# A change to a kernel

A Trainium2 kernel in raw Bass. Each change is traced through the code before it is run; then its result is given, and at the end why.

## The kernel

This version passes the check below. Parts that the changes do not touch are left out, as marked.

~~~python
from contextlib import ExitStack
import numpy as np
import concourse.bass as bass
from concourse import mybir
F32 = mybir.dt.float32
# ... lines 6 to 11 stand in the diff
P = 128
NB = 8
S = 512
NT = 4
D = 256
H = 16
DH = 64
NN = NB * NT
EPS = 1e-5
NEG = -1.0e30
CAUSAL = [0, 128, 384, 768, 1280]
# ... lines 23 to 36 left out
class Counts:
# ... lines 38 to 40 left out
        self.idle, self.over, self.count, self.landed = {True: [], False: []}, set(), {}, []
# ... lines 42 to 49 left out
    def did(self, name, *key):
        step = 16 if name[:2] in ("d_", "i_") else 1
        if not self.real:
            if name not in self.sem:
                self.begin(name)
            i = self.sem[name][0]
            self.count[i] += step
            assert key not in self.value[name], (name, key)
            self.value[name][key] = self.count[i]
        return self.sem[name][1], step
    def mark(self):
        self.landed.append([(name, *list(v)[-1]) for name, v in self.value.items() if name[:2] in ("d_", "i_")])
    def retire(self):
        for name in list(self.sem):
            if name not in self.over:
                self.over.add(name)
                self.idle[name[:2] == "i_"].append(self.sem[name])
# ... lines 67 to 69 left out
    def wait_ge(self, *conds):
        if not self.c.real:
            return
        want = {}
        flat = list(conds)
        while flat:
            x = flat.pop(0)
            if isinstance(x, list):
                flat = x + flat
            elif x is not None:
                i, sem = self.c.sem[x[0]]
                v = self.c.value[x[0]][x[1:]]
                if v > max(self.seen.get(i, 0), want.get(i, (0, 0))[0]):
                    want[i] = (v, sem)
        for i, (v, sem) in want.items():
            self.e.wait_ge(sem, v)
            self.seen[i] = v
class Cell:
    def __init__(self, ap, *over):
        self.ap, self.over = ap, list(over)
class Use:
    def __init__(self, i, cell):
        self.i, self.ap, self.room = i, cell.ap, cell.over
class Ring:
    def __init__(self, cells):
        self.cells = [c if isinstance(c, Cell) else Cell(c) for c in cells]
        self.n, self.taken = 0, {}
    def take(self, key, *over):
        if key not in self.taken:
            i = self.n % len(self.cells)
            self.n += 1
            self.taken[key] = Use(i, self.cells[i])
            self.cells[i].over = list(over)
        return self.taken[key]
    def of(self, key):
        return self.taken[key] if key in self.taken else Use(0, self.cells[0])
class Arena:
    def __init__(self, nc, start, end):
        self.nc, self.start, self.pos, self.end = nc, start, start, end
    def __call__(self, name, shape, dt=F32):
        size = int(np.prod(shape[1:])) * mybir.dt.size(dt)
        at = (self.pos + 31) // 32 * 32
# ... lines 112 to 123 left out
def at(name, *key):
    return (name, *key)
def merge(*streams):
    done, out = [0] * len(streams), []
# ... lines 128 to 137 left out
def weave(*streams):
    done = [0] * len(streams)
    total = max(n for _, n in streams)
    for k in range(1, total + 1):
        out = []
        for i, (g, n) in enumerate(streams):
            while done[i] < n * k // total:
                done[i] += 1
                out += next(g, [])
        yield out
    rest = [x for g, _ in streams for part in g for x in part]
    if rest:
        yield rest
def cols(t):
# ... lines 152 to 161 stand in the diff
    yield [("turn_x", b, 0)]
    yield [("turn_x", b, 1)]
    yield [("keys", b)]
    yield [("vals", b)]
def head_steps(b):
    yield [("turn_h", b, 0)]
    yield [("turn_h", b, 1)]
    yield [("lat", b)]
    def front(t):
        yield [("q2", b, t)]
        yield [("kv2", b, t)]
    def middle(t):
        for u in range(4):
            yield [("hs", b, t, u)]
        yield [("hs_soft", b, t)]
        yield [("hs_sum", b, t)]
        for u in range(4):
            yield [("hv", b, t, u)]
        yield [("hv_end", b, t)]
    def back(t):
        yield [("turn_o", b, t)]
        yield []
        yield [("x1", b, t)]
    for i in range(NT + 2):
        parts = []
        if i >= 2:
            parts.append((back(i - 2), 3))
        if i < NT:
            parts.append((front(i), 2))
        if 1 <= i <= NT:
            parts.append((middle(i - 1), 11))
# ... lines 193 to 262 stand in the diff
    k.order1, k.tail1 = order_one()
# ... lines 264 to 275 stand in the diff
    k.awq = sb("w_awq", [P, 2, D])
    k.bq = sb("w_bq", [P, D])
    k.wd = sb("w_wd", [P, 2, DH])
    k.bd = sb("w_bd", [DH, 1])
    k.wup = sb("w_wup", [DH + 1, 512])
    k.wout = sb("w_wout", [P, 2, D])
    k.bout = sb("w_bout", [P, D])
    k.tmpA = sb("prod", [P, 3072])
# ... lines 284 to 307 stand in the diff
    k.hT = sb("hT", [P, 2, S])
    k.latT = sb("latT", [DH + 1, S])
    k.qs = Ring([sb(f"qs{i}", [P, D]) for i in range(3)])
    k.kvs = Ring([sb(f"kvs{i}", [P, 2, D]) for i in range(3)])
    k.sc = Ring([sb(f"sc{i}", [P, D]) for i in range(2)])
# ... lines 313 to 316 left out
    k.ob.cells[0].over = [at("nvwo_mm", 0)]
    k.ob.cells[1].over = [at("d_zx", 0), at("d_ze", 0)]
# ... lines 319 to 322 left out
        cell.over = [at("wn1", 0), at("wn1", 1)]
    for step, *key in k.order1 + k.tail1:
        if step in ("hs", "hv"):
# ... lines 326 to 330 left out
    k.rS = Ring([k.ps[:, i, :] for i in (0, 1, 2, 3)])
    k.rM = Ring([k.ps[:, i, :] for i in (4, 7)])
    k.acc = [k.ps[:, i, :] for i in (5, 6)]
def ln_tiles(sb, tag, n):
    return [dict(st=sb(f"{tag}st{i}", [P, NT, 6]), mv=sb(f"{tag}mv{i}", [P, NT, 2]),
                 ve=sb(f"{tag}ve{i}", [P, NT]), rs=sb(f"{tag}rs{i}", [P, NT])) for i in range(n)]
def sync_one(k, sp, w):
    ins, did = k.ins, k.c.did
    xv = ins["x"].rearrange("b (t p) d -> b p t d", p=P)
    wkv = ins["cond_wkv"].rearrange("(c p) n -> p c n", p=P)
    nvc = ins["cond"][1:2, :].rearrange("a d -> d a")
    def once(name, dst, src):
        sp.dma_start(dst, src).then_inc(*did("d_" + name, 0))
    once("ident", cols(k.ident), ins["c_ident"])
# ... lines 345 to 351 stand in the diff
    for j in range(2):
        sp.dma_start(k.nv[DH * j:DH * j + DH, :], nvc).then_inc(*did("d_nv", j))
    once("wo", cols(k.wo), ins["cond_wo"].rearrange("(c p) n -> p c n", p=P))
    once("gout", cols(k.gout), ins["g_out"])
    once("awq", cols(k.awq), ins["attn_wq"].rearrange("(c p) n -> p c n", p=P))
    once("bq", cols(k.bq), row(ins["attn_bq"]))
    once("wd", cols(k.wd), ins["attn_wdown"].rearrange("(c p) n -> p c n", p=P))
    once("bdn", cols(k.bd), ins["attn_bdown"].rearrange("(n o) -> n o", o=1))
    sp.dma_start(k.wup[0:DH, :], ins["attn_wup"]).then_inc(*did("d_wup", 0))
    sp.dma_start(k.wup[DH:DH + 1, :], ins["attn_bup"].rearrange("(o n) -> o n", o=1)).then_inc(*did("d_wup", 1))
    once("wout", cols(k.wout), ins["attn_wout"].rearrange("(c p) n -> p c n", p=P))
    once("bout", cols(k.bout), row(ins["attn_bout"]))
    sync_one_steps(k, sp, w, k.order1)
def sync_one_steps(k, sp, w, order):
    ins, did = k.ins, k.c.did
    xv = ins["x"].rearrange("b (t p) d -> b p t d", p=P)
    for step, *key in order:
        if step == "keys":
            b = key[0]
            if b + 1 < NB:
                w.wait_ge(at("turn_x", b, 0), at("turn_x", b, 1))
# ... lines 373 to 379 stand in the diff
            for name, d in (("d_zx", k.xsd), ("d_ze", k.xed)):
                sp.dma_start(d.rearrange("(n p) d -> p n d", p=P), z.broadcast_to([P, d.shape[0] // P, D])).then_inc(*did(name, 0))
        elif step == "turn_o":
            b, t = key
            x = k.xr.of((b, t))
            w.wait_ge(x.room)
            sp.dma_start(x.ap[:, :], ins["x"][b, t * P:(t + 1) * P, :]).then_inc(*did(f"d_xr{t % 2}", b, t))
        elif step == "x1":
            b, t = key
            w.wait_ge(at("x1", b, t))
            sp.dma_start(k.x1d[b * NT + t], k.xr.of((b, t)).ap[:, :]).then_inc(*did(f"d_x1_{t % 2}", b, t))
def tensor_one(k, pe, w, order):
    did, ident = k.c.did, k.ident
    for step, *key in order:
        if step == "turn_x":
            b, c = key
            m = k.rM.take(("turn_x", b, c), at("xnT", b, c))
            w.wait_ge(at("d_ident", 0), m.room)
            for t in range(NT):
                w.wait_ge(at("norm_x", b, t))
                i = pe.transpose(m.ap[:, t * P:(t + 1) * P], k.xin[:, t, c * P:(c + 1) * P], ident[:, :])
            i.then_inc(*did("turn_x", b, c))
        elif step == "keys":
# ... lines 403 to 411 stand in the diff
            m = k.rM.take(("vals", b), at("vcp", b), at("snl", b))
            xn = k.xnT.of(b)
            w.wait_ge(at("xnT", b, 0), at("xnT", b, 1), at("d_wv", 0), at("wnull", 0), at("wnull", 1), m.room)
            for t in range(NT):
                for c in range(2):
# ... lines 417 to 423 stand in the diff
        elif step == "fold_value":
            m = k.rM.take(("fold",), at("nvwo", 0))
            w.wait_ge(at("nvb", 15), at("d_wo", 0), m.room)
            for c in range(8):
                i = pe.matmul(m.ap[0:H, 0:D], k.nvb[:, c, :], k.wo[:, c, :], start=(c == 0), stop=(c == 7))
# ... lines 429 to 465 stand in the diff
                    pt = k.ptb.of((b, 2 * p + j))
# ... lines 467 to 476 stand in the diff
            w.wait_ge(at("oc", b, p), at("d_wo", 0))
            if p == 0 and b:
                w.wait_ge([at("norm_o", b - 1, t) for t in range(NT)])
            for t in range(NT):
                i = pe.matmul(k.acc[t // 2][:, t % 2 * D:(t % 2 + 1) * D], o.ap[:, t * P:(t + 1) * P], k.wo[:, p, :],
                              start=(p == 0 and t % 2 == 0), stop=False, skip_group_check=True)
            i.then_inc(*did("wo", b, p))
        elif step == "pn_turn":
            b = key[0]
            m = k.rM.take(("pn", b), at("pnT", b))
# ... lines 487 to 493 stand in the diff
            w.wait_ge(at("pnT", b), at("nvwo", 0))
            for j in range(2):
                i = pe.matmul(k.acc[u][:, j * D:(j + 1) * D], k.pnT[:, (2 * u + j) * P:(2 * u + j + 1) * P], k.nvwo[:, :],
                              start=False, stop=True, skip_group_check=True)
            i.then_inc(*did("null", b, u))
        elif step == "turn_h":
            b, c = key
            m = k.rM.take(("turn_h", b, c), at("hT", b, c))
            w.wait_ge([at("norm_o", b, t) for t in range(NT)], m.room)
            for t in range(NT):
                i = pe.transpose(m.ap[:, t * P:(t + 1) * P], k.hn[:, t, c * P:(c + 1) * P], ident[:, :])
# ... lines 505 to 540 left out
def vector_one(k, dv, w, order):
    did = k.c.did
    rM, rS = k.rM, k.rS
    for step, *key in order:
# ... lines 545 to 550 left out
        elif step == "fold_key":
            w.wait_ge(at("d_wq", 0), at("d_nk", 0))
            for c in range(2):
                t3 = k.tmpA[:, c * 1024:(c + 1) * 1024].rearrange("p (h d) -> p h d", h=H)
                q3 = k.wq[:, c, :].rearrange("p (h d) -> p h d", h=H)
                dv.tensor_tensor(t3, q3, k.nk[:, :].unsqueeze(1).broadcast_to([P, H, DH]), ALU.mult).then_inc(*did("wn0", c))
                w.wait_ge(at("wn0", c))
                dv.tensor_reduce(k.wnull[:, c, :], t3, AX, ALU.add).then_inc(*did("wn1", c))
                w.wait_ge(at("wn1", c))
                dv.tensor_scalar(k.wnull[:, c, :], k.wnull[:, c, :], 0.125, None, ALU.mult).then_inc(*did("wnull", c))
        elif step == "fold_value":
            dv.memset(k.nvb, 0.0).then_inc(*did("nvb0", 0))
            w.wait_ge(at("nvb0", 0), at("d_nv", 0), at("d_nv", 1))
            for c in range(8):
                for j in range(2):
                    dv.tensor_copy(k.nvb[DH * j:DH * j + DH, c, 2 * c + j:2 * c + j + 1],
                                   k.nv[DH * j:DH * j + DH, :]).then_inc(*did("nvb", 2 * c + j))
            w.wait_ge(at("nvwo_mm", 0))
# ... lines 569 to 614 stand in the diff
                w.wait_ge(at("null", b - 1, 1))
            dv.tensor_copy(k.pnT[:, :], rM.of(("pn", b)).ap[0:H, :]).then_inc(*did("pnT", b))
        elif step == "null":
            b, u = key
            w.wait_ge(at("null", b, u))
            if b:
                w.wait_ge([at("norm_o", b - 1, 2 * u + j) for j in range(2)])
            ln_stats(k, dv, w, "lno", key, k.lno[u], [k.acc[u][:, 0:D], k.acc[u][:, D:2 * D]])
        elif step == "norm_o":
# ... lines 624 to 628 left out
            for j in range(2):
                dv.tensor_scalar(k.hn[:, 2 * u + j, :], k.acc[u][:, j * D:(j + 1) * D], n["mv"][:, j, 0:1], n["rs"][:, j:j + 1],
                                 ALU.subtract, ALU.mult).then_inc(*did("norm_o", b, 2 * u + j))
        elif step == "q2":
# ... lines 633 to 635 left out
            dv.tensor_tensor(q.ap[:, :], rM.of(("q2", b, t)).ap[:, 0:D], k.bq[:, :], ALU.add).then_inc(*did("q2b", b, t))
        elif step in ("hs", "hv"):
# ... lines 638 to 642 left out
        elif step == "hs_soft":
# ... lines 644 to 650 left out
            dv.tensor_tensor(s3, s3, sm.ap[:, 0, :].unsqueeze(2).broadcast_to([P, H, H]), ALU.subtract).then_inc(*did("hs_d", b, t))
        elif step == "hs_sum":
# ... lines 653 to 655 left out
            dv.tensor_reduce(sm.ap[:, 1, :], heads(s.ap[:, :]), AX, ALU.add).then_inc(*did("hs_s", b, t))
            w.wait_ge(at("hs_s", b, t))
            dv.reciprocal(sm.ap[:, 2, :], sm.ap[:, 1, :]).then_inc(*did("hs_c", b, t))
        elif step == "hv_end":
# ... lines 660 to 663 left out
            dv.tensor_tensor(o3, o3, sm.ap[:, 2, :].unsqueeze(2).broadcast_to([P, H, 16]), ALU.mult).then_inc(*did("hv_n", b, t))
        elif step == "x1":
# ... lines 666 to 668 left out
            dv.tensor_tensor(x.ap[:, :], rM.of(("x1", b, t)).ap[:, 0:D], x.ap[:, :], ALU.add).then_inc(*did("x1", b, t))
def ln_stats(k, dv, w, tag, key, n, srcs):
    did = k.c.did
# ... lines 672 to 677 left out
    dv.tensor_scalar(n["ve"][:, 0:len(srcs)], n["mv"][:, 0:len(srcs), 1], EPS, None, ALU.add).then_inc(*did(tag + "_ve", *key))
# ... lines 679 to 682 left out
def product(k, e, w, step, b, t, u):
# ... lines 684 to 694 left out
    e.tensor_tensor(out, one, two, ALU.mult).then_inc(*k.c.did(*product_done(step, b, t, u)))
def product_sum(k, dv, w, step, b, t, u):
# ... lines 697 to 704 left out
    dv.tensor_reduce(heads(dst.ap[:, :])[:, 4 * u:4 * u + 4, :], src, AX, ALU.add).then_inc(*k.c.did(step + "_r", b, t, u))
# ... lines 706 to 711 left out
def scalar_one(k, ac, w, order):
    did = k.c.did
    rM, rS = k.rM, k.rS
    for step, *key in order:
        if step == "turn_x":
            b, c = key
            xn = k.xnT.take(b, at("kmm", b), at("vmm", b), at("qmm", b, 7))
            w.wait_ge(at("turn_x", b, c), at("d_gin", 0), xn.room)
            ac.activation(xn.ap[:, c, :], rM.of(("turn_x", b, c)).ap, ACT.Identity, scale=k.gin[:, c:c + 1]).then_inc(*did("xnT", b, c))
        elif step == "norm_x":
            b, n = key[0], k.lnx[0]
            w.wait_ge(at("lnx_nm", b))
            for t in range(NT):
                ac.activation(k.xin[:, t, :], k.xin[:, t, :], ACT.Identity, bias=k.nmr[:, t:t + 1],
# ... lines 726 to 767 stand in the diff
            i = ac.activation(pt.ap[:, KEYCOL[kt]:KEYCOL[kt] + n], m.ap[:, 0:n], ACT.Copy)
            if lot == 1:
                i = ac.activation(pt.ap[:, KEYCOL[3]:KEYCOL[4]], m.ap[:, n:n + P], ACT.Copy)
            i.then_inc(*did("ptc", b, h, lot))
        elif step == "turn_h":
# ... lines 773 to 776 left out
            ac.activation(k.hT[:, c, :], rM.of(("turn_h", b, c)).ap, ACT.Identity, scale=k.gout[:, c:c + 1]).then_inc(*did("hT", b, c))
        elif step == "lat":
# ... lines 779 to 782 left out
            ac.activation(k.latT[0:DH, :], rM.of(("lat", b)).ap[0:DH, :], ACT.Identity, bias=k.bd[:, :]).then_inc(*did("latT", b))
        elif step == "kv2":
# ... lines 785 to 788 left out
            ac.activation(heads(kv.ap[:, 0, :]), m4[:, :, 0, :], ACT.Copy).then_inc(*did("kv2c", b, t, 0))
            ac.activation(kv.ap[:, 1, :].rearrange("p (d g) -> p g d", g=H), m4[:, :, 1, :], ACT.Copy).then_inc(*did("kv2c", b, t, 1))
        elif step == "hs_soft":
# ... lines 792 to 794 left out
            ac.activation(s.ap[:, :], s.ap[:, :], ACT.Exp, scale=0.25).then_inc(*did("hs_e", b, t))
        elif step == "turn_o":
# ... lines 797 to 799 left out
            ac.activation(ot.ap[:, :, :], rM.of(("turn_o", b, t)).ap[:, 0:D].rearrange("p (c k) -> p c k", c=2),
                          ACT.Copy).then_inc(*did("oT", b, t))
def gpsimd_one(k, po, w, order):
    did = k.c.did
    for step, *key in order:
        if step == "causal":
            g = key[0]
            w.wait_ge(at(f"d_bias{g}", NT - 1))
            for t in range(NT):
                d = k.bias[:, 2 * g:2 * g + 2, CAUSAL[t] + P * t:CAUSAL[t + 1]]
                po.affine_select(out=d, in_=d, compare_op=ALU.is_ge, fill=NEG, base=0, pattern=[[0, 2], [-1, P]],
                                 channel_multiplier=1).then_inc(*did("causal", g, t))
        elif step == "ln_x":
            n = k.lnx[0]
            w.wait_ge(at("lnx_ve", *key), at("mhalf", 0))
            po.tensor_tensor(n["rs"][:, 0:NT], n["ve"][:, 0:NT], k.mhalf[:, 0:NT], ALU.pow).then_inc(*did("lnx_rs", *key))
            w.wait_ge(at("minus", 0))
            po.tensor_tensor(k.nmr[:, :], n["mv"][:, :, 0], k.minus[:, :], ALU.mult).then_inc(*did("lnx_ne", *key))
            w.wait_ge(at("lnx_rs", *key), at("lnx_ne", *key))
            po.tensor_tensor(k.nmr[:, :], k.nmr[:, :], n["rs"][:, 0:NT], ALU.mult).then_inc(*did("lnx_nm", *key))
        elif step == "null":
            n = k.lno[key[1]]
            w.wait_ge(at("lno_ve", *key), at("mhalf", 0))
            po.tensor_tensor(n["rs"][:, 0:2], n["ve"][:, 0:2], k.mhalf[:, 0:2], ALU.pow).then_inc(*did("lno_rs", *key))
        elif step == "clear":
            po.memset(k.obs[1][:, :], 0.0).then_inc(*did("zero", 0))
        elif step in ("hs", "hv"):
# ... lines 827 to 829 left out
        elif step == "turn_o":
# ... lines 831 to 833 left out
            po.tensor_tensor(x.ap[:, :], x.ap[:, :], k.bout[:, :], ALU.add).then_inc(*did("xb", b, t))
# ... lines 835 to 867 left out
    sb, low = Arena(nc, k.split, k.hi), Arena(nc, k.base + 17 * 1024, k.split)
# ... lines 869 to 875 left out
    k.before = sb("ew_before", [P, E8, E8])
# ... lines 877 to 925 left out
    did = k.c.did
# ... lines 927 to 952 left out
def tensor_two(k, pe, w, order):
    did, ident = k.c.did, k.ident
# ... lines 955 to 1064 left out
    did, z = k.c.did, k.slots[tag]
# ... lines 1066 to 1093 left out
    did, z, ns = k.c.did, k.slots[tag], n + 7
# ... lines 1095 to 1114 left out
    did = k.c.did
# ... lines 1116 to 1122 left out
        elif step in ("r_soft", "r_rank", "r_cnt", "r_oh"):
# ... lines 1124 to 1177 left out
    did = k.c.did
# ... lines 1179 to 1215 left out
    did, ins = k.c.did, k.ins
# ... lines 1217 to 1330 left out
        for kt in range(NT + 1):
# ... lines 1332 to 1370 left out
def setup_three(k, nc, ins):
    sb = Arena(nc, k.end2, k.hi)
# ... lines 1373 to 1380 left out
    k.part = Ring(parts)
    k.part.cells[0].over = [at(f"d_kone{i}", 3) for i in range(8)]
# ... lines 1383 to 1389 left out
        k.va.cells[i].over = [at("m_va1", i)]
    k.mmx = Ring([sb(f"m_mx{i}", [P, NT, H]) for i in range(2)])
    k.mhl = sb("m_mhl", [4, 2, S], F32R)
    k.pt = Ring([sb(f"m_pt{i}", [P, G4, S]) for i in range(2)])
    k.of = sb("m_of", [P, S])
    k.rc = sb("m_rc", [P, NT, G4])
# ... lines 1396 to 1401 left out
    half = 4 * G4 * S * 4
# ... lines 1403 to 1410 left out
    did = k.c.did
# ... lines 1412 to 1461 left out
def tensor_three(k, pe, w, order):
    did, ident = k.c.did, k.ident
    for step, *key in order:
# ... lines 1465 to 1501 left out
        elif step == "m_st":
            b, g, kt, j = key
# ... lines 1504 to 1507 left out
        elif step == "m_av":
            b, g, kt = key
# ... lines 1510 to 1540 left out
    did = k.c.did
# ... lines 1542 to 1610 left out
def scalar_three(k, ac, w, order):
    did, ins = k.c.did, k.ins
    for step, *key in order:
# ... lines 1614 to 1630 left out
        elif step == "m_st":
            b, g, kt, j = key
# ... lines 1633 to 1653 left out
    did = k.c.did
# ... lines 1655 to 1683 left out
            po.tensor_tensor(n["rs"][:, 0:1], n["ve"][:, 0:1], k.mhalf[:, 0:1], ALU.pow).then_inc(*did("lnm_rs", b, t))
# ... lines 1685 to 1710 left out
    sb = Spaces(*k.spare)
# ... lines 1712 to 1745 left out
    did = k.c.did
# ... lines 1747 to 1775 left out
def tensor_four(k, pe, w, order):
    did, ident = k.c.did, k.ident
# ... lines 1778 to 1848 left out
    did = k.c.did
# ... lines 1850 to 1893 left out
                dv.scalar_tensor_tensor(k.hxr[:, z, :], k.x2[:, z, :], n["rs"][:, i:i + 1], k.hxr[:, z, :],
                                        ALU.mult, ALU.add).then_inc(*did("h_res", b, i))
def gating(k, dv, w, g):
    did = k.c.did
# ... lines 1898 to 1912 left out
    dv.tensor_tensor(xl, xl, qwide(1), ALU.subtract).then_inc(*did("hg_sub", g))
    w.wait_ge(at("hg_exp", g))
    dv.tensor_reduce(col(2), gl, AX, ALU.add)
    dv.tensor_reduce(quad(3), xl, AX, ALU.add).then_inc(*did("hg_add", g))
    w.wait_ge(at("hg_add", g))
    dv.reciprocal(col(4), col(2))
    dv.reciprocal(quad(5), quad(3)).then_inc(*did("hg_rec", g))
    w.wait_ge(at("hg_rec", g))
    dv.tensor_tensor(gl, gl, wide(4), ALU.mult)
    dv.tensor_tensor(xl, xl, qwide(5), ALU.mult).then_inc(*did("hg_p", g))
# ... lines 1923 to 1929 left out
    for i in range(G):
        dv.tensor_tensor(s_[:, 9:13, :, i].rearrange("p j t -> p t j"), quad(7),
                         k.hbefore[:, i, 0:G].unsqueeze(1).broadcast_to([P, n, G]), ALU.mult).then_inc(*did("hg_cnt", g, i))
    for i in range(G):
        w.wait_ge(at("hg_cnt", g, i))
        dv.tensor_reduce(s_[:, 8, :, i], s_[:, 9:13, :, i].rearrange("p j t -> p t j"), AX, ALU.add).then_inc(*did("hg_num", g, i))
# ... lines 1936 to 1938 left out
    dv.tensor_tensor(quad(7), quad(7), quad(8), ALU.mult).then_inc(*did("hg_w", g, 1))
    w.wait_ge(at("hg_w", g, 1))
    dv.tensor_tensor(quad(7), quad(7), wide(6), ALU.mult).then_inc(*did("hg_w", g, 2))
    dv.tensor_tensor(quad(3), xl[:, :, :, 0], xl[:, :, :, 1], ALU.is_ge).then_inc(*did("hg_ge", g))
    w.wait_ge(at("hg_w", g, 2), at("hg_topx", g))
    dv.tensor_tensor(quad(7), quad(7), quad(1), ALU.mult).then_inc(*did("hg_w", g, 3))
    w.wait_ge(at("hg_w", g, 3), at("hg_ge", g))
    dv.tensor_tensor(pairs[:, :, :, 0], quad(7), quad(3), ALU.mult).then_inc(*did("hg_w", g, 4))
    w.wait_ge(at("hg_w", g, 4))
    dv.tensor_tensor(pairs[:, :, :, 1], quad(7), pairs[:, :, :, 0], ALU.subtract).then_inc(*did("hg_out", g))
def scalar_four(k, ac, w, order):
    did, ins = k.c.did, k.ins
    def load(name, i, dst, src):
        ac.dma_start(dst, src).then_inc(*did("d_" + name, i))
    for step, *key in order:
# ... lines 1954 to 1967 left out
        elif step == "h_turn":
            b = key[0]
            xt = k.hxT.take(b, at("h_lg", b))
            for c in range(2):
                w.wait_ge(at("h_tr", b, c), xt.room)
                ac.activation(xt.ap[:, c, :], k.hA.of(("turn", b, c)).ap, ACT.Copy).then_inc(*did("h_xT", b, c))
        elif step == "h_score":
# ... lines 1975 to 1977 left out
            ac.activation(l.ap[:, :], k.hH.of(("score", b)).ap[0:12, :], ACT.Identity, bias=k.bgx[:, 0:1]).then_inc(*did("h_lgT", b))
        elif step == "h_gate":
# ... lines 1980 to 1982 left out
            ac.activation(l, l, ACT.Exp).then_inc(*did("hg_exp", g))
        elif step == "h_expert":
            j = key[0]
            if j < NS_H:
                t = k.hsT.take(j, at("h_h", j))
                w.wait_ge(at("h_sT_t", j), t.room)
                ac.activation(t.ap[:, :, :], k.hA.of(("e", j)).ap[:, 0:D].rearrange("p (c k) -> p c k", c=2), ACT.Copy).then_inc(*did("h_sT", j))
# ... lines 1990 to 1994 left out
        elif step == "h_collect":
# ... lines 1996 to 1998 left out
            ac.activation(g.ap[:, :], k.ident[:, :], ACT.Copy, scale=k.gsum[:, n:n + 1]).then_inc(*did("h_dg", n))
def gpsimd_four(k, po, w, order):
    did = k.c.did
    for step, *key in order:
# ... lines 2003 to 2012 left out
        elif step == "h_norm":
# ... lines 2014 to 2016 left out
            po.tensor_tensor(n["rs"][:, 0:NT], n["ve"][:, 0:NT], k.mhalf[:, 0:NT], ALU.pow).then_inc(*did("lnh_rs", b))
# ... lines 2018 to 2020 left out
        self.nc, self.ins, self.out = nc, ins, out
# ... lines 2022 to 2029 left out
        sb = Arena(nc, self.lo, self.hi)
        self.ident = sb("ident", [P, P])
# ... lines 2032 to 2043 left out
def row(v):
# ... lines 2045 to 2057 left out
def tensor_program(k, pe, w, part):
# ... lines 2059 to 2063 left out
    elif part == 2:
        tensor_two(k, pe, w, k.order2)
    elif part == 3:
        tensor_three(k, pe, w, k.order3)
    else:
# ... lines 2069 to 2080 stand in the diff
        for x in k.tail:
            (vector_one if x[0] in ONE else vector_two)(k, dv, w, [x])
    elif part == 2:
        vector_two(k, dv, w, k.order2)
    elif part == 3:
# ... lines 2086 to 2125 left out
        for part in range(PARTS):
# ... lines 2127 to 2148 left out
    before = np.tril(np.ones((8, 8), np.float32), -1)
# ... lines 2150 to 2187 left out
    ins = {k: nc.dram_tensor("in_" + k, v.shape, mybir.dt.from_np(v.dtype), kind="ExternalInput").ap()
           for k, v in arrays.items()}
# ... lines 2190 to 2193 left out
~~~

## The check

Each version is built for the chip and then run in the instruction-level simulator with its race detector on. The run must end, and the outputs must be finite and agree with the reference within bounds. A version can fail by a data race, a semaphore race, a deadlock, NaN or inf, wrong values, a read of memory that it has not written, or a refusal by the build. The simulator fills memory that was never written with NaN and refuses most reads of bytes that still belong to an earlier tile. The race detector takes semaphore waits and drains, with what follows from them, as order. Queue order serves between TensorE's matmuls and transposes, except in the row-tile case below; on another engine it does not order a compute instruction's write after an earlier compute instruction's read, whatever the distance. It also counts as data races, when nothing orders them, two engines on one PSUM bank and 32-partition quadrant, reads included; two matmuls from different row tiles of one tiling mode into one bank and quadrant; and two Pool instructions in which different Q7 cores both read or both write the same 16 partitions, the cores being counted from each operand's start partition. A wait on an engine's compute instruction covers its earlier compute instructions. Most reads of SBUF or PSUM bytes last written under another tensor's name are refused, padding included.

## Change 1, to the kernel above

~~~diff
--- before.py
+++ after.py
@@ -6,6 +6,7 @@
 F32R = mybir.dt.float32r
 I32 = mybir.dt.int32
 U8 = mybir.dt.uint8
+BF16 = mybir.dt.bfloat16
 ALU = mybir.AluOpType
 ACT = mybir.ActivationFunctionType
 AX = mybir.AxisListType.X
@@ -152,10 +153,12 @@
     return t[tuple(slice(None) for _ in t.shape)]
 def heads(ap, d=16):
     return ap.rearrange("p (h d) -> p h d", d=d)
-SEG = [1156, 898, 514, 0]
-ALL = [(1155, 1284), (898, 1155), (513, 898), (0, 513)]
-def nulls(row):
-    return row.rearrange("p (a b) -> p a b", a=2)[:, :, 512:514]
+SEG = [0, 130, 386, 772]
+ALL = [(0, 129), (129, 386), (386, 771), (771, 1284)]
+def nulls(rows):
+    return rows.rearrange("p j (a b) -> p j a b", a=2)[:, :, :, 128:130]
+def of_pair(ap, p):
+    return ap[:, :, 2 * p:2 * p + 2].rearrange("p (a b) j -> p j a b", a=2)
 def pre_steps(b):
     yield [("ln_x", b)]
     yield [("norm_x", b)]
@@ -193,70 +196,50 @@
         yield from weave(*parts)
 def order_one():
     out = [("ln_x", 0), ("norm_x", 0), ("fold_key",), ("turn_x", 0, 0), ("turn_x", 0, 1), ("keys", 0), ("vals", 0),
-           ("fold_value",), ("queries", 0, 0), ("queries", 0, 1)]
-    last = NB * H
-    def unit(n):
-        return n // H, n % H
-    def score(n):
-        if n < last:
-            for t in range(NT):
-                yield [("score", *unit(n), t)] + ([("soft", *unit(n))] if t == NT - 1 else [])
-    def turn(n):
-        if 0 <= n < last:
-            for lot in range(3):
-                yield [("turn_p", *unit(n), lot)]
-    def step(n):
-        sc, pt = score(n), turn(n - 3)
-        x = []
-        if n < H // 2:
-            x.append(("causal", n))
-        x += next(sc, [])
-        if n % 2 == 1 and n >= 5 and n - 4 < last:
-            b, h = unit(n - 4)
-            x.append(("values", b, h // 2))
-        yield x
-        yield next(sc, []) + next(pt, [])
-        x = []
-        if n % 2 == 0 and n + 4 < last:
-            b, h = unit(n + 4)
-            x.append(("queries", b, h // 2))
-        yield x
-        x = []
-        if 1 <= n <= last:
-            x.append(("normal", *unit(n - 1)))
-        yield x + next(sc, []) + next(pt, [])
-        x = next(sc, [])
-        if n % 2 == 0 and n >= 6 and n - 5 < last:
-            b, h = unit(n - 5)
-            x.append(("project", b, h // 2))
-            if h == H - 1:
-                yield x + [("pn_turn", b)]
-                yield [("null", b, 0)]
-                yield [("null", b, 1)]
-                yield [("norm_o", b, 0)]
-                yield [("norm_o", b, 1)]
-                x = []
-        yield x
-        yield [y for part in sc for y in part] + [y for part in pt for y in part]
+           ("fold_value",), ("queries", 0, 0)]
+    half = H // 2
+    last = NB * half
+    def step(m):
+        new, old, done = m < last, 1 <= m <= last, 2 <= m <= last + 1
+        n, o, d = [(x // half, x % half) for x in (m, m - 1, m - 2)]
+        score = lambda t: [("score", *n, t)] if new else []
+        soft = lambda t: [("soft", *n, t)] if new else []
+        turn = lambda *lots: [("turn_p", o[0], 2 * o[1] + j, lot) for j, lot in lots] if old else []
+        yield ([("causal", m)] if m < half else []) + score(0)
+        yield turn((0, 0), (0, 1)) + ([("nulls", *n)] if new else []) + soft(0)
+        x = ([("normal", *o)] if old else []) + ([("divide", *d)] if done else [])
+        yield x + ([("queries", (m + 1) // half, (m + 1) % half)] if m + 1 < last else [])
+        yield score(1)
+        yield turn((0, 2), (1, 0)) + soft(1) + ([("spread", *o)] if old else [])
+        x = [("project", *d)] if done else []
+        end = done and d[1] == half - 1
+        yield x + ([("pn_turn", d[0])] if end else [])
+        yield score(2)
+        yield turn((1, 1), (1, 2)) + soft(2) + ([("null", d[0], 0)] if end else [])
+        yield [("null", d[0], 1), ("norm_o", d[0], 0)] if end else []
+        yield score(3) + ([("norm_o", d[0], 1)] if end else [])
+        yield []
+        yield ([("values", *o)] if old else []) + soft(3)
     side, hd = [], None
-    for n in range(last + 6):
-        if n == H:
+    for m in range(last + 2):
+        if m == half:
             out.append(("clear",))
-        if n % H == 1 and n // H + 1 < NB:
-            side.append([pre_steps(n // H + 1), 0.18, 0.0])
-        if n >= H + 5 and (n - 5) % H == 0:
+        if m % half == 1 and m // half + 1 < NB:
+            side.append([pre_steps(m // half + 1), 0.18, 0.0])
+        if m >= half + 2 and (m - 2) % half == 0:
             if hd:
                 out += [y for part in hd[0] for y in part]
-            hd = [head_steps((n - 5) // H - 1), 0.5, 0.0]
+            hd = [head_steps((m - 2) // half - 1), 0.5, 0.0]
             side.append(hd)
-        for x in step(n):
+        for x in step(m):
             out += x
             for s in side:
                 s[2] += s[1]
                 while s[2] >= 1.0:
                     s[2] -= 1.0
                     out += next(s[0], [])
-    return out, [y for part in hd[0] for y in part]
+    out += [y for part in hd[0] for y in part]
+    return out, [y for part in head_steps(NB - 1) for y in part]
 def setup_one(k, nc, ins):
     k.split = (k.hi - 160000) // 32 * 32
     sb, top = Arena(nc, k.base, k.split), Arena(nc, k.split, k.hi)
@@ -264,12 +247,14 @@
     k.xin = sb("xin", [P, NT, D])
     k.gin = sb("w_gin", [P, 2])
     k.wq = top("w_wq", [P, 2, 1024])
-    k.wk = sb("w_wk", [P, 2, DH])
+    k.wk = sb("w_wk", [P, 2, 2, DH])
     k.wv = sb("w_wv", [P, 2, DH])
     k.nk = sb("w_nk", [P, DH])
     k.nb = sb("w_nb", [P, NT, H])
     k.nv = sb("w_nv", [P, 1])
-    k.mrow = Ring([sb(f"mrow{i}", [DH + 1, S], U8) for i in range(2)])
+    k.mrow = Ring([sb(f"mrow{i}", [P, S], U8) for i in range(2)])
+    k.mneg = Ring([sb(f"mneg{i}", [P, S], BF16) for i in range(2)])
+    k.mone1 = sb("mone1", [P, P], BF16)
     k.bias = top("bias", [P, H, 1280])
     k.wo = top("w_wo", [P, 8, D])
     k.gout = sb("w_gout", [P, 2])
@@ -284,24 +269,17 @@
     k.wnull = sb("wnull", [P, 2, H])
     k.nvwo = sb("nvwo", [H, D])
     k.xnT = Ring([top(f"xnT{i}", [P, 2, S]) for i in range(2)])
-    q6 = [top(f"qT{i}", [P, S]) for i in range(6)]
-    k.q6 = q6
-    k.qT = Ring(q6)
-    for i in range(6):
-        k.qT.cells[i].over = [at("qones", i)]
+    k.qT = Ring([top(f"qT{i}", [P, S]) for i in range(2)])
     k.oTT = Ring([top(f"oTT{i}", [P, S]) for i in range(2)])
-    k.kz2 = [top(f"kz{i}", [P, S]) for i in range(2)]
-    k.kz = Ring(k.kz2)
-    for i in range(2):
-        k.kz.cells[i].over = [at("kzeros", i)]
+    k.kz = Ring([top(f"kz{i}", [P, S]) for i in range(2)])
     k.vt = Ring([top(f"vt{i}", [P, NT, DH]) for i in range(2)])
     k.snl = Ring([sb(f"snl{i}", [P, NT, H]) for i in range(2)])
-    k.pb = Ring([top(f"pb{i}", [P, 1284]) for i in range(4)])
+    k.pb = Ring([top(f"pb{i}", [P, 2, 1284]) for i in range(2)])
     k.ptb = Ring([top(f"ptb{i}", [P, 1280]) for i in range(2)])
     k.mst = Ring([sb(f"mst{i}", [P, 2, 2, NT]) for i in range(4)])
     k.rcb = Ring([sb(f"rcb{i}", [P, NT, H]) for i in range(2)])
-    k.rcw = Ring([sb("rcw", [P, NT, P])])
-    k.rsb = Ring([sb("rsb", [P, S])])
+    k.rsb = Ring([top(f"rsb{i}", [P, S]) for i in range(3)])
+    k.rdd = nc.dram_tensor("rd_scratch", [2, H, NT, P], F32).ap()
     k.pnn = Ring([sb(f"pnn{i}", [P, NT, H]) for i in range(2)])
     k.pnT = sb("pnT", [H, S])
     k.hn = sb("hn", [P, NT, D])
@@ -345,7 +323,8 @@
     sp.dma_start(cols(k.xin), xv[0]).then_inc(*did("d_xin", 0))
     once("gin", cols(k.gin), ins["g_in"])
     once("wq", cols(k.wq), ins["cond_wq"].rearrange("(c p) n -> p c n", p=P))
-    once("wk", cols(k.wk), wkv[:, :, 0:DH])
+    for j in range(2):
+        sp.dma_start(k.wk[:, :, j, :], wkv[:, :, 0:DH]).then_inc(*did("d_wk", j))
     once("wv", cols(k.wv), wkv[:, :, DH:2 * DH])
     once("nk", cols(k.nk), ins["cond"][0:1, :].broadcast_to([P, DH]))
     once("nb", cols(k.nb), ins["null_bias"].rearrange("(o n h) -> o n h", o=1, n=1).broadcast_to([P, NT, H]))
@@ -373,7 +352,22 @@
                 sp.dma_start(cols(k.xin), xv[b + 1]).then_inc(*did("d_xin", b + 1))
             m8 = k.mrow.of(b)
             w.wait_ge(m8.room)
-            sp.dma_start(m8.ap[DH:DH + 1, :], ins["mask"][b:b + 1, :].bitcast(U8)).then_inc(*did(f"d_mrow{b % 2}", b))
+            sp.dma_start(m8.ap[:, :], ins["mask"][b:b + 1, :].bitcast(U8).broadcast_to([P, S])).then_inc(*did(f"d_mrow{b % 2}", b))
+        elif step == "normal":
+            b, p = key
+            w.wait_ge(at("rden", b, p))
+            if b > 1:
+                w.wait_ge(at(f"d_rsb{k.rsb.of((b - 2, p)).i}", b - 2, p, 1))
+            sp.dma_start(k.rdd[b % 2, 2 * p:2 * p + 2].rearrange("j t q -> q t j").unsqueeze(3),
+                         k.rcb.of(b).ap[:, :, 2 * p:2 * p + 2].unsqueeze(3)).then_inc(*did(f"d_rd{p % 2}", b, p))
+        elif step == "spread":
+            b, p = key
+            r = k.rsb.take((b, p), at("oc", b, p))
+            w.wait_ge(at(f"d_rd{p % 2}", b, p), r.room)
+            for j in range(2):
+                sp.dma_start(r.ap[DH * j:DH * j + DH, :],
+                             k.rdd[b % 2, 2 * p + j:2 * p + j + 1].rearrange("j t q -> j (t q)").broadcast_to([DH, S])
+                             ).then_inc(*did(f"d_rsb{r.i}", b, p, j))
         elif step == "clear":
             z = k.obs[1][:, :].unsqueeze(1)
             w.wait_ge(at("zero", 0))
@@ -403,9 +397,9 @@
             b = key[0]
             m = k.rM.take(("keys", b), at("kcp", b))
             xn = k.xnT.of(b)
-            w.wait_ge(at("xnT", b, 0), at("xnT", b, 1), at("d_wk", 0), m.room)
+            w.wait_ge(at("xnT", b, 0), at("xnT", b, 1), at("d_wk", 1), m.room)
             for c in range(2):
-                i = pe.matmul(m.ap[0:DH, :], k.wk[:, c, :], xn.ap[:, c, :], start=(c == 0), stop=(c == 1))
+                i = pe.matmul(m.ap, k.wk[:, c, :, :], xn.ap[:, c, :], start=(c == 0), stop=(c == 1))
             i.then_inc(*did("kmm", b))
         elif step == "vals":
             b = key[0]
@@ -417,7 +411,7 @@
                     pe.matmul(m.ap[:, t * DH:(t + 1) * DH], xn.ap[:, c, t * P:(t + 1) * P], k.wv[:, c, :],
                               start=(c == 0), stop=(c == 1))
                 for c in range(2):
-                    r = 256 + (NT - 1 - t) * H
+                    r = 256 + t * H
                     i = pe.matmul(m.ap[:, r:r + H], xn.ap[:, c, t * P:(t + 1) * P], k.wnull[:, c, :],
                                   start=(c == 0), stop=(c == 1))
             i.then_inc(*did("vmm", b))
@@ -429,37 +423,40 @@
             i.then_inc(*did("nvwo_mm", 0))
         elif step == "queries":
             b, p = key
-            m = k.rM.take(("queries", b, p), at("qcp_v", b, 2 * p), at("qcp_a", b, 2 * p + 1))
+            m = k.rM.take(("queries", b, p), at("qcp", b, p))
             xn = k.xnT.of(b)
             w.wait_ge(at("xnT", b, 0), at("xnT", b, 1), at("d_wq", 0), m.room)
             for c in range(2):
                 i = pe.matmul(m.ap, k.wq[:, c, p * P:(p + 1) * P], xn.ap[:, c, :], start=(c == 0), stop=(c == 1))
             i.then_inc(*did("qmm", b, p))
+            k.qT.take((b, p), at("S", b, p, NT - 1, 1))
+        elif step == "score":
+            b, p, t = key
+            n = P * (t + 1)
+            ms = [k.rS.take(("S", b, p, t, j), at("ttr", b, p, t, j)) for j in range(2)]
+            k.pb.take((b, p), at("T", b, 2 * p + 1, 2), at("pnn", b, p))
+            q, kz, mn = k.qT.of((b, p)), k.kz.of(b), k.mneg.of(b)
+            w.wait_ge(at("qcp", b, p), at("kcp", b), at("maskm", b), at("mone1", 1), [m.room for m in ms])
             for j in range(2):
-                k.qT.take((b, 2 * p + j), at("S", b, 2 * p + j, NT - 1))
-        elif step == "score":
-            b, h, t = key
-            n = P * (t + 1)
-            m = k.rS.take(("S", b, h, t), at("ttr", b, h, t))
-            k.pb.take((b, h), at("T", b, h, 2), at("pnn", b, h))
-            q, kz = k.qT.of((b, h)), k.kz.of(b)
-            w.wait_ge(at("qcp_a" if h % 2 else "qcp_v", b, h), at("kcp", b), at("maskm", b), m.room)
-            pe.matmul(m.ap[:, 0:n], q.ap[:, t * P:(t + 1) * P], kz.ap[:, 0:n], start=True, stop=True).then_inc(*did("S", b, h, t))
+                pe.matmul(ms[j].ap[:, 0:n], k.mone1[DH * j:DH * j + DH, :], mn.ap[DH * j:DH * j + DH, 0:n],
+                          start=True, stop=False, tile_position=(DH * j, 0))
+            for j in range(2):
+                pe.matmul(ms[j].ap[:, 0:n], q.ap[DH * j:DH * j + DH, t * P:(t + 1) * P], kz.ap[DH * j:DH * j + DH, 0:n],
+                          start=False, stop=True, tile_position=(DH * j, 0)).then_inc(*did("S", b, p, t, j))
         elif step == "turn_p":
             b, h, lot = key
-            pb = k.pb.of((b, h))
+            pb = k.pb.of((b, h // 2)).ap[:, h % 2, :]
             m = k.rS.take(("T", b, h, lot), at("ptc", b, h, lot))
             if lot == 0:
                 k.ptb.take((b, h), at("O", b, h // 2))
             w.wait_ge(m.room)
             for j, (kt, t) in enumerate(LOTS[lot]):
-                w.wait_ge(at("exp", b, h, t))
-                i = pe.transpose(m.ap[:, j * P:(j + 1) * P], pb.ap[:, SEG[t] + kt * P:SEG[t] + (kt + 1) * P], ident[:, :])
+                w.wait_ge(at("exp", b, h // 2, t, h % 2))
+                i = pe.transpose(m.ap[:, j * P:(j + 1) * P], pb[:, SEG[t] + kt * P:SEG[t] + (kt + 1) * P], ident[:, :])
             i.then_inc(*did("T", b, h, lot))
         elif step == "values":
             b, p = key
-            m, r = k.rM.take(("values", b, p), at("oc", b, p)), k.rS.take(("R", b, p), at("rsb", b, p))
-            v = k.vt.of(b)
+            m, v = k.rM.take(("values", b, p), at("oc", b, p)), k.vt.of(b)
             w.wait_ge(at("vcp", b), [at("ptc", b, 2 * p + j, lot) for j in range(2) for lot in range(3)], m.room)
             for kt in range(NT):
                 for j in range(2):
@@ -467,10 +464,6 @@
                     i = pe.matmul(m.ap[DH * j:DH * j + DH, kt * P:S], v.ap[:, kt, :], pt.ap[:, KEYCOL[kt]:KEYCOL[kt + 1]],
                                   start=(kt == 0), stop=(kt == NT - 1), tile_position=(0, DH * j))
             i.then_inc(*did("O", b, p))
-            w.wait_ge(at("rcw", b, p), r.room)
-            for t in range(NT):
-                i = pe.transpose(r.ap[:, t * P:(t + 1) * P], k.rcw.of((b, p)).ap[:, NT - 1 - t, :], ident[:, :])
-            i.then_inc(*did("R", b, p))
         elif step == "project":
             b, p = key
             o = k.oTT.of((b, p))
@@ -487,7 +480,7 @@
             pn = k.pnn.of(b)
             w.wait_ge(at("pnr", b), m.room)
             for t in range(NT):
-                i = pe.transpose(m.ap[0:H, t * P:(t + 1) * P], pn.ap[:, NT - 1 - t, :], ident[:, :])
+                i = pe.transpose(m.ap[0:H, t * P:(t + 1) * P], pn.ap[:, t, :], ident[:, :])
             i.then_inc(*did("pnT_t", b))
         elif step == "null":
             b, u = key
@@ -569,46 +562,44 @@
             dv.tensor_copy(k.nvwo[:, :], rM.of(("fold",)).ap[0:H, 0:D]).then_inc(*did("nvwo", 0))
         elif step == "keys":
             b = key[0]
-            kz, m8 = k.kz.take(b, at("S", b, H - 1, NT - 1)), k.mrow.take(b, at("maskm", b))
-            w.wait_ge(at(f"d_mrow{b % 2}", b), kz.room)
-            dv.tensor_scalar(kz.ap[DH:DH + 1, :], m8.ap[DH:DH + 1, :], 1.0, -NEG, ALU.subtract, ALU.mult).then_inc(*did("maskm", b))
+            mn, m8 = k.mneg.take(b, at("S", b, H // 2 - 1, NT - 1, 1)), k.mrow.take(b, at("maskm", b))
+            w.wait_ge(at(f"d_mrow{b % 2}", b), mn.room)
+            dv.tensor_scalar(mn.ap[:, :], m8.ap[:, :], 1.0, -NEG, ALU.subtract, ALU.mult).then_inc(*did("maskm", b))
         elif step == "vals":
             b = key[0]
             m = rM.of(("vals", b))
-            v, sn = k.vt.take(b, at("O", b, 7)), k.snl.take(b, at("nulls", b, H - 1))
+            v, sn = k.vt.take(b, at("O", b, 7)), k.snl.take(b, at("nulls", b, H // 2 - 1))
             w.wait_ge(at("vmm", b), v.room)
             dv.tensor_copy(v.ap[:, :, :], m.ap[:, 0:256]).then_inc(*did("vcp", b))
             w.wait_ge(at("d_nb", 0), sn.room)
             dv.scalar_tensor_tensor(sn.ap[:, :, :], m.ap[:, 256:256 + NT * H], -1.0, k.nb[:, :, :], ALU.mult, ALU.subtract).then_inc(*did("snl", b))
-        elif step == "queries":
+        elif step == "score":
+            b, p, t = key
+            n = P * (t + 1)
+            pb = k.pb.of((b, p))
+            ms = k.mst.take((b, p), at("rden", b, p))
+            sn = k.snl.of(b)
+            w.wait_ge([at("causal", p, i) for i in range(NT)], at("snl", b), pb.room, ms.room)
+            for j in range(2):
+                h = 2 * p + j
+                w.wait_ge(at("S", b, p, t, j))
+                dv.tensor_tensor_reduce(pb.ap[:, j, SEG[t]:SEG[t] + n], rS.of(("S", b, p, t, j)).ap[:, 0:n],
+                                        k.bias[:, h, CAUSAL[t]:CAUSAL[t + 1]], -1.0, sn.ap[:, t, h:h + 1], ALU.add, ALU.min,
+                                        ms.ap[:, 0, j, t:t + 1]).then_inc(*did("ttr", b, p, t, j))
+        elif step == "normal":
             b, p = key
-            q = k.qT.of((b, 2 * p))
-            w.wait_ge(at("qmm", b, p), q.room)
-            dv.tensor_scalar(q.ap[0:DH, :], rM.of(("queries", b, p)).ap[0:DH, :], 0.125, None, ALU.mult).then_inc(*did("qcp_v", b, 2 * p))
-        elif step == "score":
-            b, h, t = key
-            n = P * (t + 1)
-            pb = k.pb.of((b, h))
-            ms = k.mst.take((b, h // 2), [at("rden", b, h // 2 * 2 + j) for j in range(2)])
-            sn = k.snl.of(b)
-            w.wait_ge(at("S", b, h, t), [at("causal", h // 2, i) for i in range(NT)], at("snl", b), pb.room, ms.room)
-            dv.tensor_tensor_reduce(pb.ap[:, SEG[t]:SEG[t] + n], rS.of(("S", b, h, t)).ap[:, 0:n],
-                                    k.bias[:, h, CAUSAL[t]:CAUSAL[t + 1]], -1.0, sn.ap[:, NT - 1 - t, h:h + 1], ALU.add, ALU.min,
-                                    ms.ap[:, 0, h % 2, t:t + 1]).then_inc(*did("ttr", b, h, t))
-        elif step == "normal":
-            b, h = key
-            rc = k.rcb.take(b, at("pnr", b), at("rcw", b, 7))
-            w.wait_ge(at("exp", b, h, NT - 1), rc.room)
-            dv.reciprocal(rc.ap[:, :, h], k.mst.of((b, h // 2)).ap[:, 1, h % 2, :]).then_inc(*did("rden", b, h))
-        elif step == "values":
+            rc = k.rcb.take(b, at("pnr", b), [at(f"d_rd{i}", b, 6 + i) for i in range(2)])
+            w.wait_ge(at("exp", b, p, NT - 1, 1), rc.room)
+            dv.reciprocal(rc.ap[:, :, 2 * p:2 * p + 2].rearrange("p t j -> p j t"), k.mst.of((b, p)).ap[:, 1, :, :]).then_inc(*did("rden", b, p))
+        elif step == "divide":
             b, p = key
-            o = k.oTT.take((b, p), at("wo", b, p))
-            w.wait_ge(at("O", b, p), at("rsb", b, p), o.room)
-            dv.tensor_tensor(o.ap[:, :], rM.of(("values", b, p)).ap, k.rsb.of((b, p)).ap[:, :], ALU.mult).then_inc(*did("oc", b, p))
+            o, r = k.oTT.take((b, p), at("wo", b, p)), k.rsb.of((b, p))
+            w.wait_ge(at("O", b, p), at(f"d_rsb{r.i}", b, p, 1), o.room)
+            dv.tensor_tensor(o.ap[:, :], rM.of(("values", b, p)).ap, r.ap[:, :], ALU.mult).then_inc(*did("oc", b, p))
         elif step == "pn_turn":
             b = key[0]
             pn = k.pnn.of(b)
-            w.wait_ge(at("pnn", b, H - 1), at("rden", b, H - 1))
+            w.wait_ge(at("pnn", b, H // 2 - 1), at("rden", b, H // 2 - 1))
             dv.tensor_tensor(pn.ap[:, :, :], pn.ap[:, :, :], k.rcb.of(b).ap[:, :, :], ALU.mult).then_inc(*did("pnr", b))
             w.wait_ge(at("pnT_t", b))
             if b:
@@ -726,42 +717,34 @@
                               scale=n["rs"][:, t:t + 1]).then_inc(*did("norm_x", b, t))
         elif step == "keys":
             b = key[0]
-            kz = k.kz.of(b)
+            kz = k.kz.take(b, at("S", b, H // 2 - 1, NT - 1, 1))
             w.wait_ge(at("kmm", b), kz.room)
-            ac.activation(kz.ap[0:DH, :], rM.of(("keys", b)).ap[0:DH, :], ACT.Copy).then_inc(*did("kcp", b))
+            ac.activation(kz.ap[:, :], rM.of(("keys", b)).ap, ACT.Copy).then_inc(*did("kcp", b))
         elif step == "queries":
             b, p = key
-            q = k.qT.of((b, 2 * p + 1))
+            q = k.qT.of((b, p))
             w.wait_ge(at("qmm", b, p), q.room)
-            ac.activation(q.ap[0:DH, :], rM.of(("queries", b, p)).ap[DH:P, :], ACT.Copy, scale=0.125).then_inc(*did("qcp_a", b, 2 * p + 1))
+            ac.activation(q.ap[:, :], rM.of(("queries", b, p)).ap, ACT.Copy, scale=0.125).then_inc(*did("qcp", b, p))
+        elif step == "nulls":
+            b, p = key
+            pb, sn = k.pb.of((b, p)), k.snl.of(b)
+            w.wait_ge(at("snl", b), pb.room)
+            ac.activation(nulls(pb.ap), of_pair(sn.ap, p), ACT.Copy).then_inc(*did("nulls", b, p))
         elif step == "soft":
-            b, h = key
-            pb, sn = k.pb.of((b, h)), k.snl.of(b)
-            pn = k.pnn.take(b, at("pnT_t", b))
-            nm, rs = [k.mst.of((b, h // 2)).ap[:, i, h % 2, :] for i in range(2)]
-            w.wait_ge(at("snl", b), pb.room)
-            ac.activation(nulls(pb.ap), sn.ap[:, :, h].rearrange("p (a b) -> p a b", a=2), ACT.Copy).then_inc(*did("nulls", b, h))
-            w.wait_ge(at("nulls", b, h))
-            for t in range(NT):
-                part = pb.ap[:, ALL[t][0]:ALL[t][1]]
-                w.wait_ge(at("ttr", b, h, t))
-                ac.activation(part, part, ACT.Exp, bias=nm[:, t:t + 1], scale=-1.0,
-                              accum_out=rs[:, NT - 1 - t:NT - t]).then_inc(*did("exp", b, h, t))
-            w.wait_ge(at("exp", b, h, NT - 1), pn.room)
-            ac.activation(pn.ap[:, :, h].rearrange("p (a b) -> p a b", a=2), nulls(pb.ap), ACT.Copy).then_inc(*did("pnn", b, h))
-        elif step == "values":
-            b, p = key
-            r = k.rsb.take((b, p), at("oc", b, p))
-            w.wait_ge(at("R", b, p), r.room)
-            ac.activation(r.ap[:, :], rS.of(("R", b, p)).ap, ACT.Copy).then_inc(*did("rsb", b, p))
+            b, p, t = key
+            pb, ms = k.pb.of((b, p)), k.mst.of((b, p)).ap
+            w.wait_ge(at("nulls", b, p))
+            for j in range(2):
+                part = pb.ap[:, j, ALL[t][0]:ALL[t][1]]
+                w.wait_ge(at("ttr", b, p, t, j))
+                ac.activation(part, part, ACT.Exp, bias=ms[:, 0, j, t:t + 1], scale=-1.0,
+                              accum_out=ms[:, 1, j, t:t + 1]).then_inc(*did("exp", b, p, t, j))
+            if t == NT - 1:
+                pn = k.pnn.take(b, at("pnT_t", b))
+                w.wait_ge(at("exp", b, p, NT - 1, 1), pn.room)
+                ac.activation(of_pair(pn.ap, p), nulls(pb.ap), ACT.Copy).then_inc(*did("pnn", b, p))
         elif step == "turn_p":
             b, h, lot = key
-            if h % 2 and lot == 0:
-                p = h // 2
-                r = k.rcw.take((b, p), at("R", b, p))
-                w.wait_ge(at("rden", b, 2 * p), at("rden", b, 2 * p + 1), r.room)
-                ac.activation(r.ap[:, :, :].rearrange("p t (i d) -> p t i d", i=2),
-                              k.rcb.of(b).ap[:, :, 2 * p:2 * p + 2].unsqueeze(3).broadcast_to([P, NT, 2, DH]), ACT.Copy).then_inc(*did("rcw", b, p))
             m, pt = rS.of(("T", b, h, lot)), k.ptb.of((b, h))
             w.wait_ge(at("T", b, h, lot), pt.room)
             kt, n = LOTS[lot][0][0], [4, 3, 2][lot] * P
@@ -2069,12 +2052,10 @@
         tensor_four(k, pe, w, k.order4)
 def vector_program(k, dv, w, part):
     if part == 0:
-        for i, q in enumerate(k.q6):
-            dv.memset(q[DH:P, :], 0.0).then_inc(*k.c.did("qzeros", i))
-            w.wait_ge(at("qzeros", i))
-            dv.memset(q[DH:DH + 1, :], 1.0).then_inc(*k.c.did("qones", i))
-        for i, z in enumerate(k.kz2):
-            dv.memset(z[DH:P, :], 0.0).then_inc(*k.c.did("kzeros", i))
+        dv.memset(k.mone1[:, :], 0.0).then_inc(*k.c.did("mone0", 0))
+        w.wait_ge(at("mone0", 0))
+        for j in range(2):
+            dv.memset(k.mone1[DH * j:DH * j + 1, :], 1.0).then_inc(*k.c.did("mone1", j))
         dv.memset(k.latT[DH:DH + 1, :], 1.0).then_inc(*k.c.did("latones", 0))
         vector_one(k, dv, w, k.order1)
     elif part == 1:
~~~

### Trace

**Step 1. The hunks in order.**
- `BF16` is added.
- `SEG`, `ALL`, `nulls` and `of_pair` give a new layout of a 1284-column row, now per head pair.
- `order_one` is rebuilt from one head per step to one pair per step. Each step has twelve yields, with new step names `nulls`, `divide` and `spread`. `values` moves to the end, and the tail becomes `head_steps(NB - 1)`.
- `setup_one`: `wk` is doubled, `mrow` has 128 rows, `mneg` and `mone1` are new, `qT` shrinks from six to two, `pb` is 2 x [P, 2, 1284], `rsb` has three slots, `rcw` goes, and a DRAM scratch `rdd` is added.
- `sync_one`: two `d_wk` loads, a broadcast mask load, and the DRAM round trip under `normal` and `spread`.
- `tensor_one`: keys on 128 partitions, row-tiled scores over two `rS` banks, and no `R` transposes.
- `vector_one`: the mask into `mneg`, `ttr` per head of a pair, and `oc` moved from `values` to `divide`.
- `scalar_one`: one query copy, a separate `nulls`, `soft` per t, and no `rsb` or `rcw` copies.
- `vector_program`: the memsets of `mone1`.

**Step 2. Row layout.** Do the null columns match the segments? t=0 has scores 0..127 and null 128. t=1 has null 129 and scores 130..385. t=2 has scores 386..769 and null 770. t=3 has null 771 and scores 772..1283. `nulls` splits 1284 into 2 x 642 and takes 128:130, giving 128, 129, 770 and 771, in t order. `r = 256 + t * H` and `sn.ap[:, t, h:h + 1]` follow the same order, so the layout holds.

**Step 3. Mask and row tiles.** `mone1` is zeroed and `w.wait_ge(at("mone0", 0))` precedes the ones in rows 0 and 64. Each row tile then adds one copy of (mask - 1)·1e30. `ms[0]` and `ms[1]` are consecutive takes of a four-bank ring, so the two row tiles write different banks. The Trainium skill's PSUM page calls a collision only for row tiles in one bank and quadrant. Within each bank, the `start=True` and `start=False` matmuls use the same row tile. Bank reuse goes through `[m.room for m in ms]`. Nothing fails here.

**Step 4. DRAM round trip.** `normal` writes `rdd` after `rden`. `spread` waits `d_rd{p % 2}` and `r.room`. `divide` waits `d_rsb` with j=1, which is the full count of both DMAs. Scratch reuse waits for the reader of batch b-2, and `rcb` reuse waits for keys 6 and 7 of `d_rd`. The order is closed.

**Step 5. Space and operands.** In `top`, `qT` gives back 8 KiB, `rsb` takes 6 KiB and `pb` is equal. In `sb`, `mneg` (2 KiB), `mone1` and the larger `wk` are covered by the loss of `rcw` and the old `rsb` (4 KiB). The stationary operand `k.wk[:, c, :, :]` is 128 columns. No refusal appears.

**Step 6. The moved `oc`.** `values` takes a bank with `k.rM.take(("values", b, p), at("oc", b, p))`. The ring `k.rM` has only banks 4 and 7. Before the change `oc` was issued by VectorE at the same list entry `values`. Now it stands in `divide`, the third yield of the next step. Can anything between the two take `rM` twice, while VectorE needs its result before `divide`?

Side parts land after each yield. The head stream adds 0.5 per yield, so exactly one part follows each even-numbered yield of the twelve: six per step. It begins at m = 10 and is flushed at m = 18, so 8 x 6 = 48 parts have been emitted by then.

**Step 7. Counting `head_steps`.** There are three parts for `turn_h`, `turn_h`, `lat`. Weave i=0 has 2 parts, i=1..4 have 11 each, and i=5 has 3. The total is 3 + 2 + 44 + 3 = 52, so four are left for the flush at m = 18.

Weave i=4 is parts 39..49 with `back(2)` and `middle(3)`. `back` advances at k = 4, 8 and 11, so part 49 is `x1(0,2)` with `hv_end(0,3)`. Weave i=5 gives part 50 `turn_o(0,3)`, part 51 empty, and part 52 `x1(0,3)`.

**Step 8. The lists around m = 17 and 18.** At m = 17, `old` is pair 16, that is (2, 0), and the last yield holds `values(2,0)`. Part 48 follows, a product step (`hv`) with no `rM` key. The pre stream appended at m = 17 reaches 12 x 0.18 = 2.16, so only `ln_x` and `norm_x` have come out and it takes no bank here.

Then `out += [y for part in hd[0] for y in part]` puts `x1(0,2)`, `hv_end(0,3)`, `turn_o(0,3)`, `x1(0,3)` directly in the list. Only after that does step 18 run, whose third yield holds `divide(2,0)`, since d = 18 - 2 = 16.

**Step 9. Banks.** Let `values(2,0)` have slot s. `x1(0,2)` takes slot 1-s and `turn_o(0,3)` takes slot s. Its room is `[oc(2,0)]`, which `Ring.take` stored in that cell. `x1(0,3)` takes 1-s. Both names live in `rM`, as the printed consumers show: `rM.of(("turn_o", b, t))` on ScalarE and `rM.of(("x1", b, t)).ap[:, 0:D]` on VectorE. The PE lines for these two steps are left out; every printed `rM` take waits its `m.room`.

**Step 10. The cycle.** TensorE holds the transposes of `turn_o(0,3)` until `oc(2,0)`. Its matmul for `x1(0,3)` stands behind them in its queue, and also needs `oT` from those transposes. VectorE takes steps in list order. At `x1(0,3)` it reads that matmul's PSUM result, so it must await it. `oc(2,0)` is issued by VectorE only at the later `divide(2,0)`. TensorE waits for VectorE and VectorE waits for TensorE.

Could another engine release it? `oc` has one issuer, `dv.tensor_tensor(o.ap[:, :], ...)` under `divide`, so no.

**Step 11. Is it met earlier?** Ordinary gaps hold parts 6s and 6s+1, for instance 30 and 31 or 42 and 43, with one `turn_o` each and so one head take. An earlier block would still be a hang. The m = 18 flush alone is enough, and it does not depend on timing.

**Step 12. Forecast.** The layout, mask, row tiles and round trip close. The delayed release of a two-bank ring across the flush makes a circular wait on every schedule, first certain at m = 18. The remaining doubt is in the unprinted PE waits of `turn_o` and `x1`. The run is expected to stop in a deadlock.

Verdict before the run: it deadlocks (chance of passing: 6 in 100).

### Result

The version was refused by the build.

~~~text
ValueError: Your last dimension for rd_scratch ap.ap=[[1, 128], [128, 4], [512, 2]] isn't contiguous! This results in O(n) DMAs for 1 element each. Fix or silence with `dma_start(..., allow_slow_non_contiguous=True)` or `with nc.allow_non_contiguous_dma(reason=...)`, which add [1, 1] padding
  line 2120, in body: program(k, e, w, part)
  line 2031, in sync_program: sync_one(k, sp, w)
  line 343, in sync_one: sync_one_steps(k, sp, w, k.order1)
  line 361, in sync_one_steps: sp.dma_start(k.rdd[b % 2, 2 * p:2 * p + 2].rearrange("j t q -> q t j").unsqueeze(3),
~~~

## Trying a fix

The message refuses the `rd_scratch` side of the DMA under `normal`. Its pattern is q step 1 count 128, t step 128 count 4, j step 512 count 2, so every run is one element; `unsqueeze(3)` does not alter that. Step 4 checked only the order. One repair is contiguous runs on write, read and SBUF source. Storing scratch as j, q, t and `rcb` as head, t gives runs of four; `spread` stays contiguous, and `divide` undoes the order in its operand view. No other printed DMA shows the slip. Steps 6 to 10 also hold: after `values(2,0)` the flush at m = 18 lists `x1(0,3)` before `divide(2,0)`. Without the flush, the old stream's four parts follow yields 2, 4, 6 and 8, leaving only `x1(0,2)` and `turn_h(1,0)` before `divide(2,0)`.

~~~diff
--- before.py
+++ after.py
@@ -228,6 +228,4 @@
             side.append([pre_steps(m // half + 1), 0.18, 0.0])
         if m >= half + 2 and (m - 2) % half == 0:
-            if hd:
-                out += [y for part in hd[0] for y in part]
             hd = [head_steps((m - 2) // half - 1), 0.5, 0.0]
             side.append(hd)
@@ -278,7 +276,7 @@
     k.ptb = Ring([top(f"ptb{i}", [P, 1280]) for i in range(2)])
     k.mst = Ring([sb(f"mst{i}", [P, 2, 2, NT]) for i in range(4)])
-    k.rcb = Ring([sb(f"rcb{i}", [P, NT, H]) for i in range(2)])
+    k.rcb = Ring([sb(f"rcb{i}", [P, H, NT]) for i in range(2)])
     k.rsb = Ring([top(f"rsb{i}", [P, S]) for i in range(3)])
-    k.rdd = nc.dram_tensor("rd_scratch", [2, H, NT, P], F32).ap()
+    k.rdd = nc.dram_tensor("rd_scratch", [2, H, P, NT], F32).ap()
     k.pnn = Ring([sb(f"pnn{i}", [P, NT, H]) for i in range(2)])
     k.pnT = sb("pnT", [H, S])
@@ -359,6 +357,6 @@
             if b > 1:
                 w.wait_ge(at(f"d_rsb{k.rsb.of((b - 2, p)).i}", b - 2, p, 1))
-            sp.dma_start(k.rdd[b % 2, 2 * p:2 * p + 2].rearrange("j t q -> q t j").unsqueeze(3),
-                         k.rcb.of(b).ap[:, :, 2 * p:2 * p + 2].unsqueeze(3)).then_inc(*did(f"d_rd{p % 2}", b, p))
+            sp.dma_start(k.rdd[b % 2, 2 * p:2 * p + 2].rearrange("j q t -> q j t"),
+                         k.rcb.of(b).ap[:, 2 * p:2 * p + 2, :]).then_inc(*did(f"d_rd{p % 2}", b, p))
         elif step == "spread":
             b, p = key
@@ -367,5 +365,5 @@
             for j in range(2):
                 sp.dma_start(r.ap[DH * j:DH * j + DH, :],
-                             k.rdd[b % 2, 2 * p + j:2 * p + j + 1].rearrange("j t q -> j (t q)").broadcast_to([DH, S])
+                             k.rdd[b % 2, 2 * p + j:2 * p + j + 1].rearrange("j q t -> j (q t)").broadcast_to([DH, S])
                              ).then_inc(*did(f"d_rsb{r.i}", b, p, j))
         elif step == "clear":
@@ -591,15 +589,17 @@
             rc = k.rcb.take(b, at("pnr", b), [at(f"d_rd{i}", b, 6 + i) for i in range(2)])
             w.wait_ge(at("exp", b, p, NT - 1, 1), rc.room)
-            dv.reciprocal(rc.ap[:, :, 2 * p:2 * p + 2].rearrange("p t j -> p j t"), k.mst.of((b, p)).ap[:, 1, :, :]).then_inc(*did("rden", b, p))
+            dv.reciprocal(rc.ap[:, 2 * p:2 * p + 2, :], k.mst.of((b, p)).ap[:, 1, :, :]).then_inc(*did("rden", b, p))
         elif step == "divide":
             b, p = key
             o, r = k.oTT.take((b, p), at("wo", b, p)), k.rsb.of((b, p))
             w.wait_ge(at("O", b, p), at(f"d_rsb{r.i}", b, p, 1), o.room)
-            dv.tensor_tensor(o.ap[:, :], rM.of(("values", b, p)).ap, r.ap[:, :], ALU.mult).then_inc(*did("oc", b, p))
+            dv.tensor_tensor(o.ap[:, :].rearrange("p (t q) -> p t q", t=NT),
+                             rM.of(("values", b, p)).ap.rearrange("p (t q) -> p t q", t=NT),
+                             r.ap[:, :].rearrange("p (q t) -> p t q", t=NT), ALU.mult).then_inc(*did("oc", b, p))
         elif step == "pn_turn":
             b = key[0]
             pn = k.pnn.of(b)
             w.wait_ge(at("pnn", b, H // 2 - 1), at("rden", b, H // 2 - 1))
-            dv.tensor_tensor(pn.ap[:, :, :], pn.ap[:, :, :], k.rcb.of(b).ap[:, :, :], ALU.mult).then_inc(*did("pnr", b))
+            dv.tensor_tensor(pn.ap[:, :, :], pn.ap[:, :, :], k.rcb.of(b).ap[:, :, :].rearrange("p h t -> p t h"), ALU.mult).then_inc(*did("pnr", b))
             w.wait_ge(at("pnT_t", b))
             if b:
~~~

Both sides of the scratch write now end in four adjacent floats, sizes are unchanged, and `divide` pairs each reciprocal with its own t and q. At m = 18 the second bank take before `divide(2,0)` is `turn_h(1,0)`, which VectorE does not need before it, so no cycle closes. The remaining risks are the left-out waits of the head steps, where two streams now overlap for four parts, and a further fault in the row-tiled scores that the refusal hid. Chance of passing: 62 in 100.

The patched version passed the check.

The run confirms that the build accepts the new scratch order and that the outputs agree with the reference; the patched version was not run on a chip. The patch cures the refused DMA: both of its sides now end in adjacent elements, and the round trip stays. It gives up the flush that ended one head stream before the next. That hunk was not run alone, so the circular wait is not proven. Its claim rests on left-out TensorE waits. "leaving only `x1(0,2)` and `turn_h(1,0)`" is true of the `rM` takes alone: `hv_end(0,3)`, among others, also stands there.

## Why change 1 failed

The deciding rule comes from the message: in a raw Bass kernel like this one the builder refuses a DMA operand whose last dimension is not contiguous, unless told otherwise, which adds [1, 1] padding. The DMA page of the Trainium skill states the cost: such a dimension lowers to one descriptor per element. Before the change the reciprocals never left SBUF and PSUM: ScalarE spread them into `rcw`, TensorE transposed that under `R`, and ScalarE copied the result into `rsb`, so no DMA pattern had to turn q against t.

On a chip. The build refuses this version, so no program exists and nothing reaches a chip.

The trace in hindsight. Step 4 visited this DMA but asked only about order and ended "The order is closed." Step 5 then said "No refusal appears" after looking at space and `k.wk[:, c, :, :]`, never at the new DMA operands. The appended `unsqueeze(3)` was a printed sign that contiguity was at issue.

Steps 6 to 10 named a second fault, a circular wait over the two `rM` banks. No run showed it: the build stopped the failing version first, and the patched version had already lost the flush on which it depends. It also leans on TensorE waits for `turn_o` and `x1` that are not printed, so calling it certain in step 12 was too strong. Step 12 also said that the round trip closes and expected a deadlock; the build refused the write of that round trip, and no run took place. In the patched version the bank takes after `values(2,0)` and before `divide(2,0)` are `x1(0,2)` and `turn_h(1,0)`, and VectorE needs nothing from the second of them before `divide`.

To carry over. When a change adds a DMA with a rearranged operand, write out its [step, count] list from the tensor's shape and check that the last real dimension has step 1, unless the build is told on purpose to allow the other form. A trailing `unsqueeze` should not be taken as meeting that rule. Where the scratch layout is free, store it in the order in which the source lies, and let the compute engine that reads it back undo the order in its operand view.
